# ConvNeXt-style block, then 5x5 depthwise convolution with a selective scan

A Trainium2 kernel in raw Bass, and a series of changes to it. Each change is traced through the code, then its result is given.

Layer 0 runs a 7x7 depthwise convolution, a normalization and a GELU network with a residual, and writes `x1` to DRAM. Layer 1 handles eight groups of four images; each group has 84 scan steps (7 bands of 12), and every 4 steps form one of 21 runs. In a step the vector engine scans, GpSimd multiplies by the B and C rows, the scalar engine makes decays and SiLU values, and the tensor engine sums a run into `ps_y`, `Y_LAG` steps late. The same steps also carry the next group's front: window turns, convolutions and back transposes, fed by `xpad` slabs and `taps` slots that the sync queue loads. Counting semaphores order all of it, with `front_done` freeing load slots, `y_kept` freeing `ps_y` banks and `y_stored` freeing `y` slots.

## The inputs

The reference program's inputs, by name, type and shape:

~~~text
x: float32 [32, 96, 56, 56]
L0_conv_conv_w: float32 [96, 1, 7, 7]
L0_conv_conv_b: float32 [96]
L0_conv_ln_g: float32 [96]
L0_conv_ln_b: float32 [96]
L0_conv_w1: float32 [96, 384]
L0_conv_b1: float32 [384]
L0_conv_w2: float32 [384, 96]
L0_conv_b2: float32 [96]
L0_conv_layer_scale: float32 [96, 1, 1]
L1_conv_conv_w: float32 [96, 1, 5, 5]
L1_conv_conv_b: float32 [96]
L1_conv_x_proj_w: float32 [14, 96]
L1_conv_dt_w: float32 [96, 6]
L1_conv_dt_b: float32 [96]
L1_conv_A_logs: float32 [96, 4]
L1_conv_Ds: float32 [96]
~~~

## The kernel

This version passes the check below. Parts that the changes do not touch are left out, as marked.

~~~python
from contextlib import ExitStack
import numpy as np
import concourse.bass as bass
from concourse import mybir
F32 = mybir.dt.float32
F32R = mybir.dt.float32r
ALU = mybir.AluOpType
ACT = mybir.ActivationFunctionType
AX_X = mybir.AxisListType.X
ds = bass.ds
IMAGES, C, H, W = 32, 96, 56, 56
L = H * W
GI = 4
GROUPS = IMAGES // GI
ROWS = 2
TOK = ROWS * W
IMG_BLK = H // ROWS
BLOCKS = GI * IMG_BLK
BLKS = 4
BT = BLKS * TOK
BANDS = L // BT
UNITS = GI * BANDS
BANK = 512
CQ = 4
QUNITS = C // CQ
TW = 4
K1, PAD1 = 7, 3
COLS1 = W + 2 * PAD1
WIN1 = ROWS * COLS1
KT1 = (ROWS + K1 - 1) // ROWS
NWIN1 = (H + 2 * PAD1) // ROWS
TURNS1 = -(-NWIN1 // TW)
SLOTS1 = 6
FF = 4 * C
FT = FF // 128
FS = 2
LN_EPS = 1e-5
CHUNK = 7
CHUNKS = BLOCKS // CHUNK
HELD = 2
K2, PAD2 = 5, 2
COLS2 = W + 2 * PAD2
WIN2 = ROWS * COLS2
KT2 = (ROWS + K2 - 1) // ROWS
NWIN2 = (H + 2 * PAD2) // ROWS
CB = 32
CBS = C // CB
TURNS2 = 2
TW2 = NWIN2 // TURNS2
SLOTS2 = 3
HALVES = 2
SLABS = 3
AHEAD = 5
ZSTEPS = 3
U_SLOTS = 3
U_AHEAD = U_SLOTS
H_SLOTS = 6
Y_LAG = 2
Z_SLOTS = 2
DA_SLOTS = 7
DA_LEAD = 5
Y_SLOTS = 2
N, R = 4, 6
EPS = 1e-9
LOG_EPS = float(np.log(np.float32(EPS)))
TILES = GI * C // 128
STEPS = TILES * N
DT0 = 2 * N * GI
ONE = DT0 + GI * R
XD = ONE + 1
assert (BANDS * STEPS) % DA_SLOTS == 0 and (BANDS * STEPS) % H_SLOTS == 0
assert TILES == CBS and GI * CB == 128
def window_copy(win, ps_stage, n):
    i, part = n // TURNS1, n % TURNS1
    a, z = part * TW, min((part + 1) * TW, NWIN1)
    return (win[:, :, i, a:z].rearrange("p c w -> p w c"),
            ps_stage[n % 2][0:WIN1, 0:(z - a) * C].rearrange("p (w c) -> p w c", c=C))
def layer0(nc, groups, x, t1, consts, x1):
    xrow = x.rearrange("b c h w -> (b c) (h w)")
    ximg = x.rearrange("b c h w -> (b c) h w")
    with ExitStack() as ctx:
        def sb(name, shape, dt=F32):
            return ctx.enter_context(nc.sbuf_tensor(name, shape, dt))
        def pb(name):
            return ctx.enter_context(nc.psum_tensor(name, [128, BANK], F32))
        def sem(name):
            return ctx.enter_context(nc.semaphore(name))
        ident = sb("ident1", [128, 128])
        w1 = sb("w1", [C, FF])
        w1_part = [sb(f"w1_{part}", [C, FF], F32R) for part in ("high", "low")]
        w2 = sb("w2", [128, FT, C])
        w2_part = [sb(f"w2_{part}", [128, FS, C], F32R) for part in ("high", "low")]
        b1 = sb("b1", [128, FT])
        b2 = sb("b2", [C, 1])
        gain = sb("gain", [C, 1])
        shift = sb("shift", [C, 1])
        scale_col = sb("scale_col", [C, 1])
        scale_row = sb("scale_row", [128, C])
        bias_row = sb("bias_row", [TOK, C])
        xpad = sb("xpad", [C, H + 2 * PAD1, COLS1])
# ... lines 101 to 167 left out
        def staged(k):
            return conv[0:C, :, :].rearrange("p b c -> p (b c)")[:, (k - 1) * L:k * L]
        BORDERS = 4
        TURNS = GI * TURNS1
        TURN = {BANDS * (i - 1) + 3 + k: i * TURNS1 + 2 * k for i in range(1, GI) for k in range(TURNS1 // 2)}
        PREPARED = 5
        last = groups - 1
        HELD_UNITS = range(UNITS - HELD, UNITS)
        @block.sync
        def _(sp):
            c = consts
            loads = [(ident[:, :], c["ident"]), (w1[:, :], c["w1"]),
                     (w2[:, :, :], c["w2"].rearrange("(t p) c -> p t c", p=128)),
                     (b1[:, :], c["b1"]),
# ... lines 182 to 187 left out
            def load_image(f, i):
                sp.dma_start(xpad[:, PAD1:PAD1 + H, PAD1:PAD1 + W],
                             ximg[ds((f * GI + i) * C, C), :, :]).then_inc(xpad_ready, 16)
            def load_taps(q):
                slot = q % SLOTS1
                sp.dma_start(taps[slot][:, :, :, :], t1[q]).then_inc(taps_ready[slot], 16)
            def load_xres(f, u):
                sp.dma_start(xres[u % 2][:, :],
                             xrow[ds((f * GI + u // BANDS) * C, C), (u % BANDS) * BT:(u % BANDS + 1) * BT]
                             ).then_inc(xres_ready[u % 2], 16)
            sp.dma_start(*loads[0]).then_inc(ident_in, 16)
            sp.wait_ge(xpad_zero, BORDERS)
            load_image(0, 0)
# ... lines 201 to 209 left out
            def next_image(f):
                sp.wait_ge(win_turned, f * TURNS)
                load_image(f, 0)
            def conv_taps(g, more):
                for q in range(QUNITS):
                    if more or q + SLOTS1 < QUNITS:
                        sp.wait_ge(conv_done, g * QUNITS + q + 1)
                        load_taps((q + SLOTS1) % QUNITS)
            def unit(g, u, more):
                if more and (u == 0 or u % BANDS == BANDS - 1) and (u + 1) // BANDS + 1 < GI:
                    i = (u + 1) // BANDS + 1
# ... lines 221 to 229 left out
            def group(g, after):
                for u in range(UNITS - HELD):
                    unit(g, u, True)
                if after:
                    next_image(g + 2)
                conv_taps(g + 1, after)
                for u in HELD_UNITS:
                    unit(g, u, True)
# ... lines 238 to 248 left out
        def _(pool):
# ... lines 250 to 253 left out
            def rstd(g, c):
                pool.wait_ge(ln_var_ready, g * CHUNKS + c + 1)
                nc.gpsimd.tensor_tensor(ln_rstd[c % 2][:, :], ln_var[c % 2][:, :], minus_half[:, :],
                                        ALU.pow).then_inc(rstd_ready, 1)
            def h_low_part(g, u):
                for t in range(FS):
                    pool.wait_ge(h_high_ready, (g * UNITS + u) * FS + t + 1)
                    nc.gpsimd.tensor_tensor(h_low[u % 2][:, t, :], act_h[u % 2][:, t, :], h_high[u % 2][:, t, :],
                                            ALU.subtract).then_inc(h_low_ready[t], 1)
            def unit(g, u):
                h_low_part(g, u)
                for c, step in ln_at[u]:
                    if step == 4:
                        rstd(g, c)
            def group(g):
                for u in range(UNITS - HELD):
                    unit(g, u)
                for c, u in enumerate(HELD_UNITS):
                    unit(g, u)
                    rstd(g + 1, c)
# ... lines 274 to 280 left out
        def _(dve):
# ... lines 282 to 302 left out
            def keep_windows(f, n):
                dve.wait_ge(win_turned, f * TURNS + n + 1)
                nc.vector.tensor_copy(*window_copy(win, ps_stage, n)).then_inc(win_kept_dve, 1)
            def channel_sums(g, k):
                dve.wait_ge(conv_kept, g * QUNITS + 2 * k + 2)
                nc.vector.tensor_reduce(ln_part[:, :, k], conv[:, :, 2 * k * CQ:(2 * k + 2) * CQ], AX_X,
                                        ALU.add).then_inc(ln_part_ready, 1)
# ... lines 310 to 336 left out
            def normed(g, u):
                dve.wait_ge(hn_high_ready, g * UNITS + u + 1)
                nc.vector.tensor_tensor(hn_low[u % 2][:, :], ps_back[0:C, 0:BT], hn_high[u % 2][:, :],
                                        ALU.subtract).then_inc(hn_ready, 1)
            def residual(g, u):
                dve.wait_ge(down_done, g * UNITS + u + 1)
                dve.wait_ge(xres_ready[u % 2], (g * (UNITS // 2) + u // 2 + 1) * 16)
                dve.wait_ge(x1_stored[u % 2], (g * (UNITS // 2) + u // 2 + 1) * 16)
                nc.vector.scalar_tensor_tensor(x1o[u % 2][:, :], ps_down[u % 2][0:C, 0:BT], b2[:, 0:1],
                                               xres[u % 2][:, :], ALU.add, ALU.add).then_inc(x1_done, 1)
# ... lines 347 to 358 left out
            def begin(g, more, held):
                a, b = HELD_UNITS
                for c, step in ((0, 0), (0, 1), (1, 0), (0, 2), (1, 1), (0, 3), (0, 4), ("windows", 0),
# ... lines 362 to 371 left out
                    elif more:
                        keep_windows(g + 1, step)
            def unit(g, u, more):
                if u + 1 < UNITS:
                    normed(g, u + 1)
# ... lines 377 to 386 left out
            def group(g, after):
                for u in range(UNITS - HELD):
                    unit(g, u, True)
                normed(g, UNITS - 1)
                residual(g, UNITS - HELD - 1)
                keep_conv(g + 1)
                begin(g + 1, after, True)
# ... lines 394 to 411 left out
        def _(act):
            def keep_windows(f, n):
                act.wait_ge(win_turned, f * TURNS + n + 1)
                nc.scalar.activation(*window_copy(win, ps_stage, n), ACT.Copy).then_inc(win_kept_act, 1)
            def square(g, c):
                act.wait_ge(ln_centred, g * CHUNKS + c + 1)
                nc.scalar.activation(sq[c % 2][:, :, :], conv[:, c * CHUNK:(c + 1) * CHUNK, :],
                                     ACT.Square).then_inc(sq_ready, 1)
            def hn_high_part(g, u):
                act.wait_ge(back_done, g * UNITS + u + 1)
                nc.scalar.activation(hn_high[u % 2][:, :], ps_back[0:C, 0:BT],
                                     ACT.Copy).then_inc(hn_high_ready, 1)
            def gelu(g, u):
                if u >= 2:
                    act.wait_ge(down_done, g * UNITS + u - 1)
                for t in range(FT):
                    act.wait_ge(up_done, (g * UNITS + u) * FT + t + 1)
                    nc.scalar.activation(act_h[u % 2][:, t, :], ps_up[t][:, 0:BT], ACT.Gelu,
                                         bias=b1[:, t:t + 1]).then_inc(gelu_done, 1)
            def h_high_part(g, u, t):
                act.wait_ge(gelu_done, (g * UNITS + u) * FT + t + 1)
                nc.scalar.activation(h_high[u % 2][:, t, :], act_h[u % 2][:, t, :], ACT.Copy).then_inc(h_high_ready, 1)
            def begin(g, more, held):
# ... lines 435 to 456 left out
                if more:
                    keep_windows(g + 1, 5)
            def unit(g, u, more):
                gelu(g, u)
                if more and u == 0:
# ... lines 462 to 471 left out
            def group(g, after):
                for u in range(UNITS - HELD):
                    unit(g, u, True)
                hn_high_part(g, UNITS - 1)
                begin(g + 1, after, True)
# ... lines 477 to 487 left out
        def _(pe):
# ... lines 489 to 516 left out
            def back(g, u):
                pe.wait_ge(ln_scaled, g * CHUNKS + (u * BLKS + BLKS - 1) // CHUNK + 1)
                if u >= 1:
                    pe.wait_ge(hn_ready, g * UNITS + u)
                for j in range(BLKS):
                    mm = nc.tensor.transpose(ps_back[0:C, j * TOK:(j + 1) * TOK],
                                             conv[:, u * BLKS + j, :], ident[0:TOK, 0:TOK])
                mm.then_inc(back_done, 1)
# ... lines 525 to 553 left out
            def begin(g, more, held):
# ... lines 555 to 569 left out
                if more:
                    for n in (4, 5):
                        turn_windows(g + 1, False, n)
            def unit(g, u, more):
                up(g, u)
                if more and u == 0:
# ... lines 576 to 584 left out
            def group(g, after):
                for u in range(UNITS - HELD):
                    unit(g, u, True)
                back(g, UNITS - 1)
                down(g, UNITS - HELD - 1)
                convolve(g + 1)
                begin(g + 1, after, True)
# ... lines 592 to 608 left out
def layer1(nc, groups, x1, t2, consts, out):
    x1img = x1.rearrange("r (h w) -> r h w", h=H)
    bc = nc.dram_tensor("bc_dram", (BANDS, N, 2, GI, BT), F32, kind="Internal").ap()
    with ExitStack() as ctx:
        def sb(name, shape, dt=F32):
            return ctx.enter_context(nc.sbuf_tensor(name, shape, dt))
        def pb(name):
            return ctx.enter_context(nc.psum_tensor(name, [128, BANK], F32))
        def sem(name):
            return ctx.enter_context(nc.semaphore(name))
# ... lines 619 to 678 left out
        y_added = sem("y_added")
        y_kept = sem("y_kept")
        y_stored = [sem(f"y_stored{i}") for i in range(Y_SLOTS)]
        block = ctx.enter_context(nc.Block())
        last = groups - 1
        CONSTS = 16 * 6
        BORDERS = 4
        PREPARED = 4 + TILES + 1
        S = BANDS * STEPS
        RUNS = BANDS * TILES
        KEPT = (BANDS - 1) * STEPS
        CONVS = CB // CQ
        turns = [[("turn", cb, i, p) for i in range(GI) for p in range(TURNS2)] for cb in range(CBS)]
        assert len(turns[0]) == CONVS
        units, schedule, backs = [], [[] for _ in range(S)], [[] for _ in range(S)]
        def place(step, unit):
            for piece in range(HALVES if unit[0] == "conv" else 1):
                schedule[step + piece].append((len(units), piece))
            units.append(unit)
        def place_backs(step, runs):
            for t, b in runs:
                backs[step].append(len(units))
                units.append(("back", t, b, 0))
        for k in range(CONVS):
            place(k, turns[0][k])
        for cb in range(CBS):
            for k in range(CONVS):
                if cb + 1 < CBS:
                    step = CONVS + (cb * CONVS + k) * (HALVES + 1)
                else:
                    step = CONVS + cb * CONVS * (HALVES + 1) + k * HALVES
                if step == 3 * STEPS - 1 + (STEPS - 1) % 2 - 1:
                    place_backs(step, [(0, b) for b in range(3)])
# ... lines 712 to 714 left out
                if cb + 1 < CBS:
                    place(step + HALVES, turns[cb + 1][k])
        place_backs(6 * STEPS, [(2, b) for b in range(6)] + [(0, 5), (1, 5)])
        EARLY = len(units)
        place_backs(0, [(t, BANDS - 1) for t in range(TILES)])
        FRONT = len(units)
        assert FRONT == CBS * (GI * TURNS2 + CONVS) + RUNS and max(len(pieces) for pieces in schedule) == 1
        bank = [ps_front[(i + (i >= EARLY)) % 2] for i in range(FRONT)]
        unit_step = [None] * FRONT
        for step in range(S):
            for i, piece in schedule[step]:
                if piece == 0:
                    unit_step[i] = step
        kept_at = [[] for _ in range(S)]
        for step in range(S):
            for i, piece in schedule[step]:
                if units[i][0] == "turn" or piece == HALVES - 1:
                    kept_at[step + 1].append(i)
        turn_unit = [units.index(("turn", k // GI, k % GI, TURNS2 - 1)) for k in range(CBS * GI)]
        conv_unit = [units.index(("conv", k // CONVS, k % CONVS, 0)) for k in range(QUNITS)]
        back_unit = {(t, b): units.index(("back", t, b, 0)) for t in range(TILES) for b in range(BANDS)}
        PROJECT_AT = (0, 0, 1)
        XD_AT = 2
        STORE_XD_AT = 3
        DELTA_AT = (3, 5, 7)
        Z_AT = (4, 6, 8)
        SUM_AT = (7, 9, 11)
        DXS_AT, DXS_NOW = (8, 10), 1
        LOAD_B_AT, LOAD_C_AT, LOAD_C_NOW = (6, 7, 8, 9), (10, 11), {0: 2, 1: 3}
        def z_bank(t):
            return ps_prep[(1 + t) % 2]
        def y_uses(g, r):
            k = r % Y_SLOTS
            return g * len(range(k, RUNS, Y_SLOTS)) + r // Y_SLOTS
        def next_band(g, b):
            return (g, b + 1) if b + 1 < BANDS else (g + 1, 0)
        @block.sync
        def _(sp):
            sp.dma_start(ident[:, :], consts["ident"]).then_inc(ident_in, 16)
            small = [(xproj[:, :, :], consts["xproj"]),
# ... lines 755 to 758 left out
                     (a_neg[:, :, :], consts["a_logs"])]
            def load_slab(f, first, k):
                if k >= SLABS:
                    sp.wait_ge(front_done, f * FRONT + turn_unit[k - SLABS] + 1)
                elif not first:
                    sp.wait_ge(front_done, (f - 1) * FRONT + turn_unit[k - SLABS] + 1)
                rows = slice(CB * (k % SLABS), CB * (k % SLABS) + CB)
                sp.dma_start(xpad[rows, PAD2:PAD2 + H, PAD2:PAD2 + W],
                             x1img[ds((f * GI + k % GI) * C + CB * (k // GI), CB), :, :]
                             ).then_inc(slab_ready[k % SLABS], 16)
            def load_taps(f, first, k):
                if k >= SLOTS2:
                    sp.wait_ge(front_done, f * FRONT + conv_unit[k - SLOTS2] + 1)
                elif not first:
                    sp.wait_ge(front_done, (f - 1) * FRONT + conv_unit[k - SLOTS2] + 1)
                sp.dma_start(taps[k % SLOTS2][:, :, :, :], t2[k]).then_inc(taps_ready[k % SLOTS2], 16)
            loads = [(load_slab, k, turn_unit[k] - TURNS2 + 1) for k in range(CBS * GI)]
            loads += [(load_taps, k, conv_unit[k]) for k in range(QUNITS)]
            loads.sort(key=lambda load: load[2])
            sp.wait_ge(xpad_zero, BORDERS)
            for n, (load, k, _) in enumerate(loads):
                if n == SLABS:
                    for dst, src in small:
                        sp.dma_start(dst, src).then_inc(consts_in, 16)
                load(0, True, k)
            def store(g, r):
                b, t = r // TILES, r % TILES
                sp.wait_ge(y_kept, g * RUNS + r + 2)
                sp.dma_start(out.rearrange("(i c) l -> c i l", c=C)[t * CB:(t + 1) * CB, ds(g * GI, GI),
                                                                    b * BT:(b + 1) * BT],
                             y[r % Y_SLOTS][:, :]).then_inc(y_stored[r % Y_SLOTS], 16)
            def store_xd(f, b):
                sp.wait_ge(xd_ready, f * BANDS + b + 1)
                sp.dma_start(bc[b].rearrange("n k m l -> (n k m) l"), xd[0:DT0, :]).then_inc(xd_stored, 16)
            def row(b, which, n):
                return bc[b, n, which].partition_broadcast(CB)
            def load_b(f, b, n, first=False):
                if first:
                    sp.wait_ge(xd_stored, 16)
                else:
                    sp.wait_ge(u_done, f * S + b * STEPS - N + n + 1)
                sp.dma_start(b_rows[n][:, :], row(b, 0, n)).then_inc(b_in[n], 16)
            def load_c(f, b, n, first=False):
                if not first:
                    sp.wait_ge(hc_done, f * S + b * STEPS - N + n + 1)
                sp.dma_start(c_rows[n][:, :], row(b, 1, n)).then_inc(c_in[n], 16)
            def first_slabs(f):
                for load, k, _ in loads[:SLABS]:
                    load(f, False, k)
            def group(g, ahead, first=False):
                todo = loads[SLABS:] if ahead else []
                for s in range(S):
                    b, j = s // STEPS, s % STEPS
                    f, fb = next_band(g, b)
                    if ahead == 2 and s == S - 2 * STEPS:
                        first_slabs(g + 2)
                    while todo and unit_step[todo[0][2]] <= s + AHEAD:
                        load, k, _ = todo.pop(0)
                        load(g + 1, False, k)
                    if ahead or b + 1 < BANDS:
                        if j == STORE_XD_AT:
                            store_xd(f, fb)
                        if j in LOAD_B_AT:
                            load_b(f, fb, LOAD_B_AT.index(j))
                        if j in LOAD_C_AT:
                            load_c(f, fb, LOAD_C_AT.index(j))
                    if j in LOAD_C_NOW and not (first and b == 0):
                        load_c(g, b, LOAD_C_NOW[j])
                    if s >= N + Y_LAG + 1 and (s - N - Y_LAG - 1) % N == 0:
                        store(g, (s - N - Y_LAG - 1) // N)
                store(g, RUNS - 1)
            assert last > 1
            first_slabs(1)
            store_xd(0, 0)
            for n in range(N):
                load_b(0, 0, n, True)
            for n in range(N):
                load_c(0, 0, n, True)
            group(0, 2, True)
            with sp.Fori(1, last - 1) as g:
                group(g, 2)
            group(last - 1, 1)
            group(last, 0)
            for k in range(Y_SLOTS):
                sp.wait_ge(y_stored[k], (groups * len(range(k, RUNS, Y_SLOTS)) + 1) * 16)
        @block.gpsimd
        def _(pool):
            nc.gpsimd.memset(zeros[:, :], 0.0).then_inc(prepared, 1)
            nc.gpsimd.memset(q_first[:, :], float(np.float32(1) / np.float32(EPS))).then_inc(prepared, 1)
            nc.gpsimd.memset(log_eps[:, 0:1], -LOG_EPS).then_inc(prepared, 1)
            for k in range(Y_SLOTS):
                pool.sem_inc(y_stored[k], 16)
            pool.sem_inc(y_kept, 1)
            pool.sem_inc(h_done, 1)
            pool.sem_inc(gated, 1)
            pool.sem_inc(y_added, H_SLOTS)
            pool.wait_ge(prepared, PREPARED)
            def times_x(f, b, t, first=False):
                pool.wait_ge(delta_ready, f * RUNS + b * TILES + t + 1)
                if not first:
                    pool.wait_ge(u_done, (f * BANDS + b - 1) * STEPS + (t + 1) * N)
                nc.gpsimd.tensor_tensor(dxs[:, t, :], delta[:, t, :], xs[:, t, b * BT:(b + 1) * BT],
                                        ALU.mult).then_inc(dxs_ready, 1)
            def times_b(g, s, first=False):
                b, t, n = s // STEPS, s % STEPS // N, s % N
                if t == 0:
                    pool.wait_ge(b_in[n], (g * BANDS + b + 1) * 16)
                if n == 0:
                    pool.wait_ge(dxs_ready, g * RUNS + s // N + 1)
                if not first:
                    pool.wait_ge(gated, g * S + s - U_SLOTS + 2)
                nc.gpsimd.tensor_tensor(u[s % U_SLOTS][:, :], dxs[:, t, :], b_rows[n][:, :],
                                        ALU.mult).then_inc(u_done, 1)
# ... lines 872 to 882 left out
            def group(g, more, first=False):
                for s in range(S):
                    b, j = s // STEPS, s % STEPS
                    f, fb = next_band(g, b)
                    prepare = more or b + 1 < BANDS
                    if s > 0:
                        times_c(g, s - 1)
                    if prepare and j in DXS_AT:
                        times_x(f, fb, DXS_AT.index(j))
                    if j == DXS_NOW:
                        times_x(g, b, TILES - 1, b == 0 and first)
                    if prepare and j + U_AHEAD == STEPS - N:
                        pool.wait_ge(xd_stored, (f * BANDS + fb + 1) * 16)
                    if s + U_AHEAD < S:
                        times_b(g, s + U_AHEAD)
                    elif more:
                        times_b(g + 1, s + U_AHEAD - S)
                times_c(g, S - 1)
# ... lines 901 to 909 left out
        def _(dve):
# ... lines 911 to 915 left out
            for t in range(TILES):
                nc.vector.tensor_scalar(skip[:, t, :], ident[:, :], ds_col[:, t:t + 1], None,
                                        ALU.mult).then_inc(prepared, 1)
            dve.wait_ge(a_ready, 1)
            nc.vector.tensor_scalar(a_neg[:, :, :], a_neg[:, :, :], -1.0, None, ALU.mult).then_inc(prepared, 1)
            def sum_delta(f, b, t, first=False):
                n = f * RUNS + b * TILES + t + 1
                dve.wait_ge(z_step, n * ZSTEPS)
                if not first:
                    dve.wait_ge(d_a_ready, (f * BANDS + b - 1) * STEPS + (t + 1) * N)
                    dve.wait_ge(dxs_ready, n - TILES)
                nc.vector.scalar_tensor_tensor(delta[:, t, :], z_bank(t)[:, 0:BT], 0.0, z_log[t % Z_SLOTS][:, :],
                                               ALU.max, ALU.add).then_inc(delta_ready, 1)
            def scan_q(g, s):
                b, j = s // STEPS, s % STEPS
                dve.wait_ge(d_a_ready, g * S + s + 1)
                dve.wait_ge(h_done, g * S + max(s, 1))
                if s > 1:
                    dve.wait_ge(q_kept, g * KEPT + min(s - 1, KEPT))
                first = q_first[:, 0:1] if b == 0 else q_last[:, j:j + 1]
                nc.vector.tensor_tensor_scan(ps_q[s % 2][:, 0:BT], d_a[s % DA_SLOTS][:, :],
                                             no_q.broadcast_to([128, BT]), first,
                                             ALU.mult, ALU.add).then_inc(q_done, 1)
            def keep_q(g, s):
                b, j = s // STEPS, s % STEPS
                if b + 1 < BANDS:
                    dve.wait_ge(q_done, g * S + s + 1)
                    nc.vector.tensor_copy(q_last[:, j:j + 1], ps_q[s % 2][:, BT - 1:BT]).then_inc(q_kept, 1)
            def gate(g, s):
                b = s // STEPS
                dve.wait_ge(q_done, g * S + s + 1)
                if b + 1 < BANDS:
                    dve.wait_ge(q_kept, g * KEPT + s + 1)
                dve.wait_ge(u_done, g * S + s + 1)
                nc.vector.scalar_tensor_tensor(ps_q[s % 2][:, 0:BT], ps_q[s % 2][:, 0:BT], 1.0, u[s % U_SLOTS][:, :],
                                               ALU.min, ALU.mult).then_inc(gated, 1)
# ... lines 952 to 961 left out
            def group(g, more):
                scan_q(g, 0)
                for s in range(S):
                    b, j = s // STEPS, s % STEPS
                    f, fb = next_band(g, b)
                    keep_q(g, s)
                    gate(g, s)
                    if (more or b + 1 < BANDS) and j in SUM_AT:
                        sum_delta(f, fb, SUM_AT.index(j))
                    if s + 1 < S:
                        scan_q(g, s + 1)
                    scan_h(g, s)
# ... lines 974 to 980 left out
        def _(act):
# ... lines 982 to 992 left out
            def silus(f, burst):
                act.preload_act_table_set("silu_and_others")
                for i in burst:
                    _, t, b, _ = units[i]
                    act.wait_ge(front_done, f * FRONT + i + 1)
                    nc.scalar.activation(xs[:, t, b * BT:(b + 1) * BT], bank[i][:, 0:BT], ACT.Silu,
                                         bias=conv_bias[:, t:t + 1]).then_inc(front_kept, 1)
                act.preload_act_table_set("natural_log_exp_and_others")
            def keep_xd(f, b, first=False):
                act.wait_ge(xd_done, f * BANDS + b + 1)
                if not first:
                    act.wait_ge(z_done, (f * BANDS + b) * TILES)
                    act.wait_ge(xd_stored, (f * BANDS + b) * 16)
                nc.scalar.activation(xd[:, :], ps_prep[0][0:XD, 0:BT], ACT.Identity,
                                     bias=one_rows[:, 0:1]).then_inc(xd_ready, 1)
            def softplus(f, b, t, late, first=False):
                n = (f * RUNS + b * TILES + t) * ZSTEPS
                z = z_log[t % Z_SLOTS][:, :]
                if late:
                    act.wait_ge(z_step, n + 2)
                    nc.scalar.activation(z, z, ACT.Ln, bias=1.0).then_inc(z_step, 1)
                    return
                act.wait_ge(z_done, f * RUNS + b * TILES + t + 1)
                if t >= Z_SLOTS:
                    act.wait_ge(delta_ready, f * RUNS + b * TILES + t - Z_SLOTS + 1)
                elif not first:
                    act.wait_ge(delta_ready, f * RUNS + b * TILES)
                nc.scalar.activation(z, z_bank(t)[:, 0:BT], ACT.Abs).then_inc(z_step, 1)
                act.wait_ge(z_step, n + 1)
                nc.scalar.activation(z, z, ACT.Exp, scale=-1.0).then_inc(z_step, 1)
            def clip_a(g, s, first=False):
                b, t, n = s % S // STEPS, s % STEPS // N, s % N
                if n == 0:
                    act.wait_ge(delta_ready, g * RUNS + s // N + 1)
                if not first:
                    act.wait_ge(h_done, g * S + s - DA_SLOTS + 2)
                nc.scalar.activation(d_a[s % DA_SLOTS][:, :], delta[:, t, :], ACT.Relu, bias=log_eps[:, 0:1],
                                     scale=a_neg[:, t, n:n + 1]).then_inc(clipped, 1)
            def exp_a(g, s):
                act.wait_ge(clipped, g * S + s + 1)
                nc.scalar.activation(d_a[s % DA_SLOTS][:, :], d_a[s % DA_SLOTS][:, :], ACT.Exp,
                                     bias=LOG_EPS).then_inc(d_a_ready, 1)
            def keep_y(g, r):
                act.wait_ge(y_added, g * S + (r + 1) * N + H_SLOTS)
                act.wait_ge(y_stored[r % Y_SLOTS], (y_uses(g, r) + 1) * 16)
                nc.scalar.activation(y[r % Y_SLOTS][:, :], ps_y[r % Y_SLOTS][:, 0:BT], ACT.Copy).then_inc(y_kept, 1)
            def group(g, more):
                for s in range(S):
                    b, j = s // STEPS, s % STEPS
                    f, fb = next_band(g, b)
                    ahead = s + DA_LEAD
                    if more or ahead < S:
                        clip_a(g, ahead)
                    if more:
                        for i in kept_at[s]:
                            keep_front(g + 1, i)
                    if s >= N + Y_LAG and (s - N - Y_LAG) % N == 0:
                        keep_y(g, (s - N - Y_LAG) // N)
                    if more or ahead < S:
                        exp_a(g, ahead)
                    if more or b + 1 < BANDS:
                        if j == XD_AT:
                            keep_xd(f, fb)
                        if j - 1 in Z_AT:
                            softplus(f, fb, Z_AT.index(j - 1), True)
                        if j in Z_AT:
                            softplus(f, fb, Z_AT.index(j), False)
                    if s == 0:
                        silus(g, backs[0])
                    elif more and backs[s]:
                        silus(g + 1, backs[s])
                keep_y(g, RUNS - 1)
            act.preload_act_table_set("natural_log_exp_and_others")
            act.wait_ge(consts_in, CONSTS)
# ... lines 1067 to 1084 left out
            group(last, False)
        @block.tensor
        def _(pe):
            def front_waits(f, i, first=False):
                kind, cb, k, p = units[i]
                need = i if i == EARLY else i - 1
                if kind == "turn":
                    slab = cb * GI + k
                    pe.wait_ge(slab_ready[slab % SLABS], (f * (CBS * GI // SLABS) + slab // SLABS + 1) * 16)
                elif kind == "conv":
                    n = cb * CONVS + k
                    pe.wait_ge(taps_ready[n % SLOTS2], (f * (QUNITS // SLOTS2) + n // SLOTS2 + 1) * 16)
                    need = max(need, units.index(("turn", cb, GI - 1, TURNS2 - 1)) + 1)
                else:
                    need = max(need, units.index(("conv", cb, CONVS - 1, 0)) + 1)
                if need > 0 or not first:
                    pe.wait_ge(front_kept, f * FRONT + need)
            def front(i, piece):
                kind, cb, k, p = units[i]
                if kind == "turn":
                    slab = cb * GI + k
                    rows = slice(CB * (slab % SLABS), CB * (slab % SLABS) + CB)
                    pixels = xpad[rows, :, :].rearrange("p r w -> p (r w)")
                    for w in range(TW2):
                        mm = nc.tensor.transpose(bank[i][0:WIN2, w * CB:(w + 1) * CB],
                                                 pixels[:, (p * TW2 + w) * WIN2:(p * TW2 + w + 1) * WIN2],
                                                 ident[rows, rows])
                else:
                    n = cb * (CB // CQ) + k
                    for c in range(piece * CQ // HALVES, (piece + 1) * CQ // HALVES):
                        for w in range(KT2):
                            mm = nc.tensor.matmul(
                                bank[i][0:TOK, c * BLOCKS:(c + 1) * BLOCKS],
                                taps[n % SLOTS2][0:WIN2, c, w, :],
                                win[cb % 2][:, k * CQ + c, :, w:w + IMG_BLK],
                                start=(w == 0), stop=(w == KT2 - 1))
                if kind == "turn" or piece == HALVES - 1:
                    mm.then_inc(front_done, 1)
            def back(f, i):
                _, t, b, _ = units[i]
                front_waits(f, i)
                for j in range(BLKS):
                    mm = nc.tensor.transpose(bank[i][:, j * TOK:(j + 1) * TOK],
                                             conv[:, b * BLKS + j, t * 128:(t + 1) * 128], ident[0:TOK, 0:TOK])
                mm.then_inc(front_done, 1)
            def project(f, b, t, first=False):
                pe.wait_ge(front_kept, f * FRONT + back_unit[t, b] + 1)
                if t == 0 and not first:
                    pe.wait_ge(delta_ready, f * RUNS + (b - 1) * TILES + 2)
                mm = nc.tensor.matmul(ps_prep[0][0:XD, 0:BT], xproj[:, t, :], xs[:, t, b * BT:(b + 1) * BT],
                                      start=(t == 0), stop=(t == TILES - 1))
                if t == TILES - 1:
                    mm.then_inc(xd_done, 1)
            def delta_rows(f, b, t, first=False):
                if t == 0:
                    pe.wait_ge(xd_ready, f * BANDS + b + 1)
                    if not first:
                        pe.wait_ge(delta_ready, f * RUNS + b * TILES)
                if t == 2:
                    pe.wait_ge(delta_ready, f * RUNS + b * TILES + 1)
                z = z_bank(t)
                nc.tensor.matmul(z[:, 0:BT], dtw[:, t, :], xd[:, :],
                                 start=True, stop=True).then_inc(z_done, 1)
            def add_y(g, s):
                b, t, n = s // STEPS, s % STEPS // N, s % N
                r = b * TILES + t
                total = ps_y[r % Y_SLOTS][:, 0:BT]
                if n == 0:
                    pe.wait_ge(y_kept, g * RUNS + max(r - Y_SLOTS + 1, 0) + 1)
                    nc.tensor.matmul(total, skip[:, t, :], xs[:, t, b * BT:(b + 1) * BT],
                                     start=True, stop=False)
                pe.wait_ge(hc_done, g * S + s + 1)
                nc.tensor.matmul(total, ident[:, :], h[s % H_SLOTS][:, :],
                                 start=False, stop=(n == N - 1)).then_inc(y_added, 1)
            def group(g, more):
                for s in range(S):
                    b, j = s // STEPS, s % STEPS
                    f, fb = next_band(g, b)
                    starts = [i for i, piece in schedule[s] if piece == 0] if more else []
                    burst = backs[s] if more or s == 0 else []
                    if not burst:
                        for i in starts:
                            front_waits(g + 1, i)
                    if s >= Y_LAG:
                        add_y(g, s - Y_LAG)
                    if burst:
                        for i in burst:
                            back(g if s == 0 else g + 1, i)
                        for i in starts:
                            front_waits(g + 1, i)
                    pieces = schedule[s] if more else []
                    if s >= Y_LAG:
                        for i, piece in pieces:
                            front(i, piece)
                    if more or b + 1 < BANDS:
                        for t in range(TILES):
                            if j == PROJECT_AT[t]:
                                project(f, fb, t)
                        if j in DELTA_AT:
                            delta_rows(f, fb, DELTA_AT.index(j))
                    if s < Y_LAG:
                        for i, piece in pieces:
                            front(i, piece)
                for s in range(S - Y_LAG, S):
                    add_y(g, s)
            pe.wait_ge(ident_in, 16)
            for i in range(EARLY):
                if units[i][0] == "back":
                    back(0, i)
                else:
                    front_waits(0, i, True)
                    for piece in range(HALVES if units[i][0] == "conv" else 1):
                        front(i, piece)
            pe.wait_ge(prepared, PREPARED)
            for t in range(TILES):
                project(0, 0, t, True)
            for t in range(TILES):
                delta_rows(0, 0, t, True)
            if last:
                with pe.Fori(0, last) as g:
                    group(g, True)
            group(last, False)
def banded(w, k):
    cols = W + k - 1
    kt = (ROWS + k - 1) // ROWS
    t = np.zeros((C, kt * ROWS, cols, ROWS, W), np.float32)
    for o in range(ROWS):
        for j in range(W):
            t[:, o:o + k, j:j + k, o, j] = w
    t = t.reshape(QUNITS, CQ, kt, ROWS * cols, TOK).transpose(0, 3, 1, 2, 4)
    return np.pad(t, ((0, 0), (0, 128 - ROWS * cols), (0, 0), (0, 0), (0, 0)))
def lay_out(i):
    channel, image = np.divmod(np.arange(128), GI)
    def rows(a):
        a = a.reshape((TILES, CB) + a.shape[1:]).swapaxes(0, 1)
        return np.ascontiguousarray(np.repeat(a, GI, axis=0))
    xproj = np.zeros((128, TILES, XD), np.float32)
    dtw = np.zeros((XD, TILES, 128), np.float32)
# ... lines 1223 to 1225 left out
    for t in range(TILES):
        for p in range(128):
# ... lines 1228 to 1234 left out
            dtw[ONE, t, p] = i["L1_conv_dt_b"][c]
    return {
        "x": i["x"], "t1": banded(i["L0_conv_conv_w"][:, 0], K1), "ident": np.eye(128, dtype=np.float32),
        "w1": i["L0_conv_w1"], "w2": i["L0_conv_w2"], "b1": np.ascontiguousarray(i["L0_conv_b1"].reshape(FT, 128).T), "b2": i["L0_conv_b2"],
# ... lines 1239 to 1245 left out
def program(nc, groups, a, out):
    x1 = nc.dram_tensor("x1_dram", (IMAGES * C, L), F32, kind="Internal").ap()
    layer0(nc, groups, a["x"], a["t1"], a, x1)
    layer1(nc, groups, x1, a["t2"], a, out)
def kernel(**inputs):
    import concourse.bacc as bacc
    from concourse.bass_utils import run_bass_kernel_spmd
    nc = bacc.Bacc("TRN2", target_bir_lowering=False, num_devices=1)
    arrays = {name: np.ascontiguousarray(a) for name, a in lay_out({k: np.asarray(v) for k, v in inputs.items()}).items()}
    a = {name: nc.dram_tensor(f"in_{name}_dram", v.shape, mybir.dt.from_np(v.dtype), kind="ExternalInput").ap()
         for name, v in arrays.items()}
    out = nc.dram_tensor("out_dram", (IMAGES * C, L), F32, kind="ExternalOutput").ap()
    program(nc, GROUPS, a, out)
    r = run_bass_kernel_spmd(nc, [{f"in_{name}_dram": v for name, v in arrays.items()}], core_ids=[0])
    return r.results[0]["out_dram"].reshape(IMAGES, C, H, W)
~~~

## The check

Each version is built for the chip and then run in the instruction-level simulator with its race detector on. The run must end, and the outputs must be finite and agree with the reference within bounds. A version can fail by a data race (a PSUM bank conflict among them), a semaphore race, a deadlock, NaN or inf, wrong values, a read of memory that it has not written, or a refusal by the build. The simulator fills memory that was never written with NaN and refuses most reads of bytes that still belong to an earlier tile.

## Change 1, to the kernel above

~~~diff
--- before.py
+++ after.py
@@ -55,7 +55,7 @@
 U_SLOTS = 3
 U_AHEAD = U_SLOTS
 H_SLOTS = 6
-Y_LAG = 2
+Y_LAG = 3
 Z_SLOTS = 2
 DA_SLOTS = 7
 DA_LEAD = 5
@@ -805,8 +805,13 @@
             def first_slabs(f):
                 for load, k, _ in loads[:SLABS]:
                     load(f, False, k)
+            def begin_at(load, k, unit):
+                last_use = {load_slab: turn_unit, load_taps: conv_unit}[load]
+                slots, pieces = {load_slab: (SLABS, 1), load_taps: (SLOTS2, HALVES)}[load]
+                free = unit_step[last_use[k - slots]] + pieces + 1 if k >= slots else 0
+                return max(unit_step[unit] - AHEAD, free)
             def group(g, ahead, first=False):
-                todo = loads[SLABS:] if ahead else []
+                todo = sorted(loads[SLABS:], key=lambda load: begin_at(*load)) if ahead else []
                 for s in range(S):
                     b, j = s // STEPS, s % STEPS
                     f, fb = next_band(g, b)
@@ -826,7 +831,11 @@
                         load_c(g, b, LOAD_C_NOW[j])
                     if s >= N + Y_LAG + 1 and (s - N - Y_LAG - 1) % N == 0:
                         store(g, (s - N - Y_LAG - 1) // N)
-                store(g, RUNS - 1)
+                    while todo and begin_at(*todo[0]) <= s:
+                        load, k, _ = todo.pop(0)
+                        load(g + 1, False, k)
+                for r in range(RUNS - 2, RUNS):
+                    store(g, r)
             assert last > 1
             first_slabs(1)
             store_xd(0, 0)
@@ -1145,14 +1154,14 @@
                 z = z_bank(t)
                 nc.tensor.matmul(z[:, 0:BT], dtw[:, t, :], xd[:, :],
                                  start=True, stop=True).then_inc(z_done, 1)
+            def skip_y(g, r):
+                b, t = r // TILES, r % TILES
+                pe.wait_ge(y_kept, g * RUNS + max(r - Y_SLOTS + 1, 0) + 1)
+                nc.tensor.matmul(ps_y[r % Y_SLOTS][:, 0:BT], skip[:, t, :], xs[:, t, b * BT:(b + 1) * BT],
+                                 start=True, stop=False)
             def add_y(g, s):
-                b, t, n = s // STEPS, s % STEPS // N, s % N
-                r = b * TILES + t
-                total = ps_y[r % Y_SLOTS][:, 0:BT]
-                if n == 0:
-                    pe.wait_ge(y_kept, g * RUNS + max(r - Y_SLOTS + 1, 0) + 1)
-                    nc.tensor.matmul(total, skip[:, t, :], xs[:, t, b * BT:(b + 1) * BT],
-                                     start=True, stop=False)
+                n = s % N
+                total = ps_y[s // N % Y_SLOTS][:, 0:BT]
                 pe.wait_ge(hc_done, g * S + s + 1)
                 nc.tensor.matmul(total, ident[:, :], h[s % H_SLOTS][:, :],
                                  start=False, stop=(n == N - 1)).then_inc(y_added, 1)
@@ -1167,6 +1176,8 @@
                             front_waits(g + 1, i)
                     if s >= Y_LAG:
                         add_y(g, s - Y_LAG)
+                    if s % N == Y_LAG - 1:
+                        skip_y(g, s // N)
                     if burst:
                         for i in burst:
                             back(g if s == 0 else g + 1, i)
~~~

The change raises `Y_LAG` to 3, moves the skip matmul into `skip_y`, orders `todo` by `begin_at` with a second issuing loop, and stores two runs after the step loop. Two things are to be checked: whether `skip_y` opens each `ps_y` bank after its previous run is kept and before its `add_y` matmuls, and whether every `front_done` wait in `todo` is met without later sync-queue work.

`skip_y(g, r)` runs at PE step 4r + 2, for r = 0 to 20. In that step `add_y(g, 4r - 1)`, the last of run r - 1, precedes it, and `add_y(g, 4r)` follows at step 4r + 3; the Trainium skill's TensorE page says matmuls complete in program order. Its wait is `g * RUNS + max(r - Y_SLOTS + 1, 0) + 1` on `y_kept`. One count is the initial increment, so runs up to r - 2, the last user of bank r % 2, are kept; for runs 0 and 1 the whole previous group is. Each bank opens with `start=True` after its last read.

`begin_at` returns at least `unit_step[unit] - AHEAD`. Once the upper loop stops, `todo[0]` lies past s + 5, so the lower loop never pops. A load at the top of step s waits on a reader of PE step s or earlier: slab 3 at s = 1 on the turn of step 1, taps 19 at s = 57 on the second half of conv 16, also step 57. Fronts up to step s use loads queued at sync step s - 4 or before, so no such wait needs later sync work. `store` takes runs 0 to 18 at steps 8 to 80, and the final loop takes 19 and 20.

Verdict: it passes the check.

Result: the version passed the check.

## Change 2, on top of change 1

~~~diff
--- before.py
+++ after.py
@@ -817,9 +817,6 @@
                     f, fb = next_band(g, b)
                     if ahead == 2 and s == S - 2 * STEPS:
                         first_slabs(g + 2)
-                    while todo and unit_step[todo[0][2]] <= s + AHEAD:
-                        load, k, _ = todo.pop(0)
-                        load(g + 1, False, k)
                     if ahead or b + 1 < BANDS:
                         if j == STORE_XD_AT:
                             store_xd(f, fb)
~~~

The change removes the loop that issues `todo` loads at the top of a step, leaving the one at the step's end that goes by `begin_at`. Two things are to be checked: whether `todo` is empty when each group's steps end, and whether the tensor engine's waits on `slab_ready` and `taps_ready` are met by loads that the sync queue reaches without needing the fronts held behind those waits.

`S` is 84, and the remaining loop pops while `begin_at(*todo[0]) <= s`, over a list sorted by that value. The largest belongs to taps 23: conv 20 starts at step 64, so `free` is 64 + 2 + 1 = 67, against a start of 70 for conv 23. `todo` is therefore empty after step 67 of a group that has one.

Slab 3 has the value 3 and its first turn is at step 6; slab 4 has 6 against 10, and later slabs keep that lead of 4. Taps 0 to 17 lead by 5 steps, taps 18 by 4, taps 19 to 23 by 3. `free` lies two steps past the slot's last reader, so a load at step s waits on PE step s - 2 or earlier.

The sync step's `store`, at step 4r + 8, needs `keep_y` of ACT step 4r + 7 and `add_y` of PE step 4r + 6. Sync step s thus needs PE steps up to s - 1, whose fronts use loads queued by step s - 4. Every load stands in the queue ahead of any wait that its front must satisfy.

Verdict: it passes the check.

Result: the version passed the check.

## Change 3, to the kernel above

This one passes the check and is taken as given; a later change starts from it.

~~~diff
--- before.py
+++ after.py
@@ -805,8 +805,13 @@
             def first_slabs(f):
                 for load, k, _ in loads[:SLABS]:
                     load(f, False, k)
+            def begin_at(load, k, unit):
+                last_use = {load_slab: turn_unit, load_taps: conv_unit}[load]
+                slots, pieces = {load_slab: (SLABS, 1), load_taps: (SLOTS2, HALVES)}[load]
+                free = unit_step[last_use[k - slots]] + pieces + 1 if k >= slots else 0
+                return max(unit_step[unit] - AHEAD, free)
             def group(g, ahead, first=False):
-                todo = loads[SLABS:] if ahead else []
+                todo = sorted(loads[SLABS:], key=lambda load: begin_at(*load)) if ahead else []
                 for s in range(S):
                     b, j = s // STEPS, s % STEPS
                     f, fb = next_band(g, b)
~~~

## Change 4, on top of change 3

~~~diff
--- before.py
+++ after.py
@@ -817,9 +817,6 @@
                     f, fb = next_band(g, b)
                     if ahead == 2 and s == S - 2 * STEPS:
                         first_slabs(g + 2)
-                    while todo and unit_step[todo[0][2]] <= s + AHEAD:
-                        load, k, _ = todo.pop(0)
-                        load(g + 1, False, k)
                     if ahead or b + 1 < BANDS:
                         if j == STORE_XD_AT:
                             store_xd(f, fb)
@@ -831,6 +828,9 @@
                         load_c(g, b, LOAD_C_NOW[j])
                     if s >= N + Y_LAG + 1 and (s - N - Y_LAG - 1) % N == 0:
                         store(g, (s - N - Y_LAG - 1) // N)
+                    while todo and begin_at(*todo[0]) <= s:
+                        load, k, _ = todo.pop(0)
+                        load(g + 1, False, k)
                 store(g, RUNS - 1)
             assert last > 1
             first_slabs(1)
~~~

The change moves the issue of `todo` loads from the top of a step to its end, after `store`, and tests `begin_at` instead of `unit_step`. Two things are to be checked: whether each load is issued early enough that the tensor engine's `slab_ready` and `taps_ready` waits close no cycle with `store`'s `y_kept` wait, and whether `todo` is empty when each group's steps end.

With `Y_LAG = 2`, `store(g, r)` stands at sync step 4r + 7. Its `y_kept` wait needs `keep_y` of ACT step 4r + 6, which needs `add_y(g, 4r + 3)` of PE step 4r + 5. So sync step s asks for nothing past ACT and PE step s - 1 there.

A load now leaves at the end of step `begin_at`. Slab 3 leaves at 3 for a turn at step 6, slab 4 at 6 for one at step 10, and later slabs also lead by 4. Taps lead by 5 up to taps 17, by 4 for taps 18, and by 3 for taps 19 to 23, such as 59 against 62. Fronts of PE steps up to s - 1 therefore use loads queued by step s - 4, ahead of that `store`. A load's own `front_done` wait concerns a reader at least two steps back, because `free` adds `pieces + 1`. The circle cannot close.

The list runs in order of `begin_at`, whose maximum is 67, for taps 23: 64 + 2 + 1. The loop tests up to s = 83, so every load is issued inside its group.

Verdict: it passes the check.

Result: the version passed the check.

## Change 5, on top of change 2

~~~diff
--- before.py
+++ after.py
@@ -55,7 +55,7 @@
 U_SLOTS = 3
 U_AHEAD = U_SLOTS
 H_SLOTS = 6
-Y_LAG = 3
+Y_LAG = 2
 Z_SLOTS = 2
 DA_SLOTS = 7
 DA_LEAD = 5
@@ -817,6 +817,9 @@
                     f, fb = next_band(g, b)
                     if ahead == 2 and s == S - 2 * STEPS:
                         first_slabs(g + 2)
+                    while todo and unit_step[todo[0][2]] <= s + AHEAD:
+                        load, k, _ = todo.pop(0)
+                        load(g + 1, False, k)
                     if ahead or b + 1 < BANDS:
                         if j == STORE_XD_AT:
                             store_xd(f, fb)
@@ -828,11 +831,7 @@
                         load_c(g, b, LOAD_C_NOW[j])
                     if s >= N + Y_LAG + 1 and (s - N - Y_LAG - 1) % N == 0:
                         store(g, (s - N - Y_LAG - 1) // N)
-                    while todo and begin_at(*todo[0]) <= s:
-                        load, k, _ = todo.pop(0)
-                        load(g + 1, False, k)
-                for r in range(RUNS - 2, RUNS):
-                    store(g, r)
+                store(g, RUNS - 1)
             assert last > 1
             first_slabs(1)
             store_xd(0, 0)
@@ -1173,8 +1172,6 @@
                             front_waits(g + 1, i)
                     if s >= Y_LAG:
                         add_y(g, s - Y_LAG)
-                    if s % N == Y_LAG - 1:
-                        skip_y(g, s // N)
                     if burst:
                         for i in burst:
                             back(g if s == 0 else g + 1, i)
~~~

The change returns `Y_LAG` to 2, restores the `unit_step` loading loop and the single final `store`, and deletes the call of `skip_y`, leaving its definition and `add_y` as they are. Two things are to be checked: whether each run's sum in `ps_y` starts fresh and includes the `skip` product, and whether the first matmul of a run is ordered after `keep_y` has read that bank.

`add_y` issues one matmul per step, `nc.tensor.matmul(total, ident[:, :], h[s % H_SLOTS][:, :],` with `start=False`. The only matmul into `ps_y` with `start=True`, and the only one that reads `skip`, is in `skip_y`, which nothing calls. At PE step 2 of group 0 layer 1's first access to `ps_y[0]` is therefore an accumulating one.

`pb` makes tensors of one bank, and layer 1 indexes two each of `ps_front`, `ps_prep`, `ps_q` and `ps_y`: all eight banks. Layer 0 also indexes eight, two each of `ps_stage` and `ps_down`, three of `ps_up` and the one `ps_back`, so `ps_y[0]` lies where layer 0's matmuls wrote. The Trainium skill's PSUM page says that a matmul without `first_mm` adds wherever an earlier matmul left the bit set. Run 0 reads layer 0's leftovers, bytes that `ps_y[0]` never had written; on a chip the sums would be wrong, and the `skip` product is missing too.

The tensor engine's `y_kept` wait also stood only in `skip_y`; `add_y` waits on `hc_done` alone. From run 2 a bank's first matmul has no `y_kept` wait of its own and adds to the old sum. That begins at step 10, after the refused read at step 2.

Verdict: it reads memory that it has not written, or goes out of bounds.

Result: the version read memory that it had not written, or went out of bounds.

~~~text
RuntimeError: Attempt to read data for psum tensor ps_y0 (id: 15) accessed memory that's potentially conflicting with
  - ps_down0 (line 85, 
~~~
